# Pacing the Pool engine's indirect scatters with short iota instructions into a two-slot scratch tile

A Trainium2 kernel in raw Bass, reviewed for correctness before it was run.

## The reference

~~~python
import numpy as np
import jax
import jax.numpy as jnp
def _softmax(x, axis=-1):
    return jax.nn.softmax(x, axis=axis)
def _gelu(x):
    return jax.nn.gelu(x, approximate=True)
def _silu(x):
    return jax.nn.silu(x)
def _sigmoid(x):
    return jax.nn.sigmoid(x)
def _layernorm(x, axis=-1, eps=1e-05):
    m = jnp.mean(x, axis=axis, keepdims=True)
    v = jnp.var(x, axis=axis, keepdims=True)
    return (x - m) / jnp.sqrt(v + eps)
def _scatter_add(tgt, idx, src, axis=0):
    return tgt.at[idx].add(src)
def _segment_sum(src, seg, n):
    return jax.ops.segment_sum(src, seg, n)
kernel_name = 'mk_macaron_d1_jaxref_r8_0ca6c4'
def setup_inputs(seed: int=0):
    np.random.seed(seed)
    _w = jnp.asarray
    def _L0_attn_setup():
        import jax, jax.numpy as jnp
        import numpy as np
        B, S, H = (8, 512, 128)
        WIN = 128
        TOPK = max(1, int(WIN * 0.25))
        EPS = 1e-05
        NEG_SLOPE = 0.01
        key = jax.random.key(seed)
        ks = jax.random.split(key, 8)
        w_scale = 1.0 / np.sqrt(H)
        return {'x': jax.random.normal(ks[0], (B, S, H), jnp.float32), 'Wq': jax.random.uniform(ks[1], (H, H), jnp.float32, -w_scale, w_scale), 'bq': jax.random.uniform(ks[2], (H,), jnp.float32, -w_scale, w_scale), 'Wk': jax.random.uniform(ks[3], (H, H), jnp.float32, -w_scale, w_scale), 'bk': jax.random.uniform(ks[4], (H,), jnp.float32, -w_scale, w_scale), 'Wv': jax.random.uniform(ks[5], (H, H), jnp.float32, -w_scale, w_scale), 'bv': jax.random.uniform(ks[6], (H,), jnp.float32, -w_scale, w_scale), 'gamma': jnp.ones((H,), jnp.float32), 'beta': jnp.zeros((H,), jnp.float32)}
    _L0_attn_in = _L0_attn_setup()
    def _L0_ffn_setup():
        import jax, jax.numpy as jnp
        import numpy as np
        LN_EPS = 1e-05
        def _swiglu(h, w_gate_up, w_down):
            gu = h @ w_gate_up.T
            gate, up = jnp.split(gu, 2, axis=-1)
            return jax.nn.silu(gate) * up @ w_down.T
        key = jax.random.key(seed)
        ks = jax.random.split(key, 6)
        d_model, d_ff, E = (128, 512, 8)
        shared_d_ff = d_ff // 4
        routed_d_ff = d_ff - shared_d_ff
        B, S = (4, 256)
        x = jax.random.normal(ks[0], (B, S, d_model), dtype=jnp.float32)
        ln_gamma = jnp.ones((d_model,), jnp.float32)
        ln_beta = jnp.zeros((d_model,), jnp.float32)
        router_w = jax.random.normal(ks[1], (E, d_model), jnp.float32) * 0.02
        gate_up_w = jax.random.normal(ks[2], (E, 2 * routed_d_ff, d_model), jnp.float32) * (1.0 / np.sqrt(d_model))
        down_w = jax.random.normal(ks[3], (E, d_model, routed_d_ff), jnp.float32) * (1.0 / np.sqrt(routed_d_ff))
        shared_gate_up_w = jax.random.normal(ks[4], (2 * shared_d_ff, d_model), jnp.float32) * (1.0 / np.sqrt(d_model))
        shared_down_w = jax.random.normal(ks[5], (d_model, shared_d_ff), jnp.float32) * (1.0 / np.sqrt(shared_d_ff))
        return dict(x=x, ln_gamma=ln_gamma, ln_beta=ln_beta, router_w=router_w, gate_up_w=gate_up_w, down_w=down_w, shared_gate_up_w=shared_gate_up_w, shared_down_w=shared_down_w)
    _L0_ffn_in = _L0_ffn_setup()
    _d = {'L0_attn_x': _L0_attn_in['x'], 'L0_attn_Wq': _L0_attn_in['Wq'], 'L0_attn_bq': _L0_attn_in['bq'], 'L0_attn_Wk': _L0_attn_in['Wk'], 'L0_attn_bk': _L0_attn_in['bk'], 'L0_attn_Wv': _L0_attn_in['Wv'], 'L0_attn_bv': _L0_attn_in['bv'], 'L0_attn_gamma': _L0_attn_in['gamma'], 'L0_attn_beta': _L0_attn_in['beta'], 'L0_ffn_ln_gamma': _L0_ffn_in['ln_gamma'], 'L0_ffn_ln_beta': _L0_ffn_in['ln_beta'], 'L0_ffn_router_w': _L0_ffn_in['router_w'], 'L0_ffn_gate_up_w': _L0_ffn_in['gate_up_w'], 'L0_ffn_down_w': _L0_ffn_in['down_w'], 'L0_ffn_shared_gate_up_w': _L0_ffn_in['shared_gate_up_w'], 'L0_ffn_shared_down_w': _L0_ffn_in['shared_down_w']}
    _x0 = _d['L0_attn_x']
    _d['L0_attn_x'] = jax.random.normal(jax.random.fold_in(jax.random.key(seed), 1), (8, 512, 128), dtype=_x0.dtype)
    del _x0
    return _d
def reference(L0_attn_x, L0_attn_Wq, L0_attn_bq, L0_attn_Wk, L0_attn_bk, L0_attn_Wv, L0_attn_bv, L0_attn_gamma, L0_attn_beta, L0_ffn_ln_gamma, L0_ffn_ln_beta, L0_ffn_router_w, L0_ffn_gate_up_w, L0_ffn_down_w, L0_ffn_shared_gate_up_w, L0_ffn_shared_down_w):
    def _L0_attn_ref(x, Wq, bq, Wk, bk, Wv, bv, gamma, beta):
        import jax, jax.numpy as jnp
        import numpy as np
        B, S, H = (8, 512, 128)
        WIN = 128
        TOPK = max(1, int(WIN * 0.25))
        EPS = 1e-05
        NEG_SLOPE = 0.01
        b, s, h = x.shape
        nw = s // WIN
        xw = x.reshape(b, nw, WIN, h)
        q = jnp.einsum('bnwh,oh->bnwo', xw, Wq) + bq
        k = jnp.einsum('bnwh,oh->bnwo', xw, Wk) + bk
        v = jnp.einsum('bnwh,oh->bnwo', xw, Wv) + bv
        scores = jnp.einsum('bnqh,bnkh->bnqk', q, k) / np.float32(np.sqrt(H))
        _, top_idx = jax.lax.top_k(scores, TOPK)
        mask = jnp.put_along_axis(jnp.zeros(scores.shape, bool), top_idx, True, axis=-1, inplace=False)
        masked = jnp.where(mask, scores, -jnp.inf)
        masked = masked - jnp.max(masked, axis=-1, keepdims=True)
        attn = jax.nn.softmax(masked, axis=-1)
        out = jnp.einsum('bnqk,bnkh->bnqh', attn, v).reshape(b, s, h)
        out = jnp.where(out >= 0, out, NEG_SLOPE * out)
        r = out + x
        mu = jnp.mean(r, axis=-1, keepdims=True)
        var = jnp.var(r, axis=-1, keepdims=True)
        return (r - mu) / jnp.sqrt(var + EPS) * gamma + beta
    def _L0_ffn_ref(x, ln_gamma, ln_beta, router_w, gate_up_w, down_w, shared_gate_up_w, shared_down_w):
        import jax, jax.numpy as jnp
        import numpy as np
        LN_EPS = 1e-05
        def _swiglu(h, w_gate_up, w_down):
            gu = h @ w_gate_up.T
            gate, up = jnp.split(gu, 2, axis=-1)
            return jax.nn.silu(gate) * up @ w_down.T
        B, S, D = x.shape
        E = router_w.shape[0]
        top_k = 2
        xt = x.reshape(-1, D)
        mu = jnp.mean(xt, axis=-1, keepdims=True)
        var = jnp.mean(jnp.square(xt - mu), axis=-1, keepdims=True)
        normed = (xt - mu) * jax.lax.rsqrt(var + LN_EPS) * ln_gamma + ln_beta
        logits = normed.astype(jnp.float32) @ router_w.T
        probs = jax.nn.softmax(logits, axis=-1)
        top_v, top_i = jax.lax.top_k(probs, top_k)
        gates = jax.nn.softmax(top_v, axis=-1)
        comb = jnp.sum(jax.nn.one_hot(top_i, E, dtype=gates.dtype) * gates[..., None], axis=1)
        out = jnp.zeros_like(normed)
        for e in range(E):
            y = _swiglu(normed, gate_up_w[e], down_w[e])
            out = out + comb[:, e, None] * y
        out = out + _swiglu(normed, shared_gate_up_w, shared_down_w)
        return out.reshape(B, S, D)
    x = L0_attn_x
    x = x + 0.5 * _L0_ffn_ref(_layernorm(x, axis=-1), L0_ffn_ln_gamma, L0_ffn_ln_beta, L0_ffn_router_w, L0_ffn_gate_up_w, L0_ffn_down_w, L0_ffn_shared_gate_up_w, L0_ffn_shared_down_w)
    x = x + _L0_attn_ref(_layernorm(x, axis=-1), L0_attn_Wq, L0_attn_bq, L0_attn_Wk, L0_attn_bk, L0_attn_Wv, L0_attn_bv, L0_attn_gamma, L0_attn_beta)
    x = x + 0.5 * _L0_ffn_ref(_layernorm(x, axis=-1), L0_ffn_ln_gamma, L0_ffn_ln_beta, L0_ffn_router_w, L0_ffn_gate_up_w, L0_ffn_down_w, L0_ffn_shared_gate_up_w, L0_ffn_shared_down_w)
    return x
_drawn_inputs = setup_inputs
def setup_inputs(seed=0):
    import zlib
    import numpy as np
    out = dict(_drawn_inputs(seed))
    spreads = {'L0_attn_gamma': (1.0, 0.2),
     'L0_attn_beta': (0.0, 0.1),
     'L0_ffn_ln_gamma': (1.0, 0.2),
     'L0_ffn_ln_beta': (0.0, 0.1)}
    factors = {'L0_attn_bq': 4.704, 'L0_attn_bk': 8.0}
    for name, (base, spread) in spreads.items():
        noise = np.random.default_rng([zlib.crc32(name.encode()), seed]).standard_normal(out[name].shape)
        drawn = base * np.exp(spread * noise) if base else spread * noise
        out[name] = jnp.asarray(drawn.astype(out[name].dtype))
    for name, factor in factors.items():
        out[name] = (out[name] * factor).astype(out[name].dtype)
    return out
~~~

## The kernel before

This version passed the check below.

Parts that the change does not touch are left out, as marked.

~~~python
import itertools
from collections import namedtuple
from contextlib import ExitStack
import concourse.bass as bass
from concourse import mybir
F32 = mybir.dt.float32
BF16 = mybir.dt.bfloat16
I32 = mybir.dt.int32
ALU = mybir.AluOpType
ACT = mybir.ActivationFunctionType
AX_X = mybir.AxisListType.X
P = 128
D = 128
NT = 32
TB = 4
STEPS = 8
GROUPS = ((3, 3, 2), (7, 1))
LISTS = ((2, 3, 6, 8), (3, 5, 6, 7, 8))
NG = sum(len(g) for g in GROUPS)
FIRST_CHAINS = (0, 1, 2, 3, 5, 8)
LATE = (3,)
EMPTY_AT = ()
RING, XRING = STEPS, 4
NE = 8
FF = 384
FC = FF // P
XW = D + 1
RESULTS = 2 * NT * P
YB = 12
EPS = 1e-5
SCALE = 128 ** -0.5
SLOPE = 0.01
TAKEN = -3.0e38
TAKEN_BELOW = -2.9e38
RSQRT_SEED = float(0x5F3759DF)
KTOP = 32
NSTEP = 3
def sums(counts):
    return tuple(itertools.accumulate(counts, initial=0))
SPARE = NE - 1
Phase = namedtuple("Phase", "layer group steps at lo hi blocks first last")
def phases():
    group = 0
    for layer in range(2):
        for lo, end in itertools.pairwise(sums(GROUPS[layer])):
            listed, at = 0, lo
            for to in (n for n in LISTS[layer] if lo < n <= end):
# ... lines 48 to 52 left out
PHASE = tuple(phases())
PHASES = len(PHASE)
FLUSHES = sums(p.last for p in PHASE)
FIRST = sums(p.blocks for p in PHASE)
STEPS_OF = tuple(p.steps for p in PHASE if p.last)
REGION = tuple(TB * n * P + P for n in STEPS_OF)
ROWS = tuple(NE * r + SPARE * P for r in REGION)
ROW0 = sums(ROWS)
GROUP_ROWS = -(-ROW0[-1] // NG)
MOST_B = max(p.blocks for p in PHASE)
Turn = namedtuple("Turn", "a A J p mixed searched routed")
def turns():
    searched = [[None] * EMPTY_AT.count(s) + [s] for s in range(STEPS)]
    a = [None, None, *itertools.chain(*searched), None, None]
    of = [(a[n], a[n - 1], a[n - 2], None if n + 1 == len(a) or a[n + 1] in LATE else a[n + 1]) for n in range(2, len(a))]
    for n, t in enumerate(of):
        yield Turn(*t, *(sum(u[k] is not None for u in of[:n + 1]) for k in (1, 0, 2)))
TURNS = tuple(turns())
ALONE = (0,) + LATE
LAST_G = STEPS_OF[-1]
RUNS = (0, FIRST[len(LISTS[0])], FIRST[-1])
WEAVE = {
# ... lines 75 to 92 left out
VALUES, AFTER, AFTER_LATE, PICKS, SHARED, SHARED_LATE = 9, 13, 12, 19, 26, 31
def block_parts(ahead=True):
    for e in range(NE):
        yield e, 4
    for lo, hi in itertools.pairwise(RUNS):
        down = lo
        if ahead:
            yield lo, 0
        for B in range(lo, hi):
            if not ahead:
                yield B, 0
            elif B + 1 < hi:
                yield B + 1, 0
            yield B, 1
            if B > lo and B in FIRST:
                yield B - 1, 3
                down = B
            yield B, 2
            upto = B if B + 1 in FIRST else B - 1
            while down < upto:
                yield down, 3
                down += 1
        yield hi - 1, 3
class Weave:
    def __init__(self, name, kinds, make, ahead=True):
        counts = [[0] * int(w[1:]) if w[0] == "z" else [int(w)] for w in WEAVE[name].split()]
        self.counts = itertools.chain(*counts)
        self.parts = (p for p in block_parts(ahead) if p[1] in kinds)
        self.make = make
    def __call__(self):
        for _ in range(next(self.counts)):
            self.make(*next(self.parts))
    def rest(self):
        assert next(self.counts, None) is None
        for p in self.parts:
            self.make(*p)
def macaron(nc, x, wq, bq, wk, bk, wv, bv, ga, ba, gf, bf, rw, guw, dnw, sguw, sdnw, out, xs, yt):
    ctx = ExitStack()
    with ctx:
        def sb(name, shape, dt=F32):
            return ctx.enter_context(nc.sbuf_tensor(name, shape, dt))
        def sem(name):
            return ctx.enter_context(nc.semaphore(name))
        def bank(name):
            return ctx.enter_context(nc.psum_tensor(name, [P, TB, P], F32))
        ps_g = bank("ps_g0"), bank("ps_g1")
        ps_u, ps_h = bank("ps_u"), bank("ps_h")
        ps_x, ps_y = bank("ps_x"), bank("ps_y")
        w0, w1 = bank("w0"), bank("w1")
        weight_banks = ps_g[0], ps_u, ps_h, ps_x, ps_y, ps_g[1]
        ps_lg = w1[:, 0, 0:TB * NE].rearrange("p (t e) -> p t e", e=NE)
        ps_pf = w1[:, 1, 0:(TB + 1) * NE].rearrange("p (t e) -> p t e", e=NE)
        def ff(t):
            return t[:, 0:FC, :].rearrange("p c f -> p (c f)")
        ident = sb("ident", [P, P])
        upper = sb("upper", [P, P], BF16)
        ones = sb("ones", [P, P], BF16)
        one_f = sb("one_f", [P, P])
        first_w = sb("first_w", [P, NE])
        region0 = sb("region0", [P, NG, NE])
        blk_no = sb("blk_no", [P, MOST_B])
        blk_row = sb("blk_row", [P, MOST_B])
        result_no = sb("result_no", [P, NT, 2], I32)
        pads = sb("pads", [P, NE + SPARE, XW])
        ga_b, ba_b, bv_b = (sb(n, [P, D]) for n in ("ga_b", "ba_b", "bv_b"))
        bq_c, bk_c, gf_c, bf_c = (sb(n, [P, 1]) for n in ("bq_c", "bk_c", "gf_c", "bf_c"))
        raw_gu = sb("raw_gu", [P, NE, 2 * FC, D])
        raw_dn = sb("raw_dn", [P, NE, FF])
        raw_sm = sb("raw_sm", [P, 6, P])
        raw_rw = sb("raw_rw", [NE, D])
        gu_t = sb("gu_t", [P, NE, 2 * FF])
        dn_t = sb("dn_t", [P, NE, FF])
        sm_t = sb("sm_t", [P, 6, P])
        rw_t = sb("rw_t", [P, NE])
        sg_t, su_t, sd_t, wq_t, wk_t, wv_t = (sm_t[:, n, :] for n in range(6))
        xres = sb("xres", [P, NT, D])
        lg_all = sb("lg_all", [P, NT, NE])
        oh_all = sb("oh_all", [P, 2, NT, NE])
        m1_all = sb("m1_all", [P, NT])
        gates = sb("gates", [P, 2, NT])
        run = sb("run", [P, NE])
        bn6 = sb("bn6", [P, NT, 6])
        mv = sb("mv", [P, NT, 2])
        var_e = sb("var_e", [P, NT])
        rstd = sb("rstd", [P, NT])
        nw_t = sb("nw_t", [P, NT])
        nmr = sb("nmr", [P, NT])
        zz = [sb(f"zz{n}", [P, TB, 2, XW]) for n in range(RING)]
        nz_t = sb("nz_t", [P, TB, P])
        sel = sb("sel", [P, 2 * TB + 1, NE], BF16)
        pos = sb("pos", [P, TB, NE])
        r8 = sb("r8", [P, TB, NE])
        r8b = sb("r8b", [P, TB, NE])
        r16 = sb("r16", [P, 2, TB, NE])
        f4 = sb("f4", [P, TB])
        s_idx = [sb(f"s_idx{n}", [P, 2, TB], I32) for n in range(RING)]
        sg = sb("sg", [P, TB * P])
        sh = sb("sh", [P, TB, P])
        yg = [sb(f"yg{n}", [P, TB, 2, D]) for n in range(2)]
        raw_gu_row = raw_gu[:].rearrange("p e c d -> p (e c d)")
        ends_of_yg = sums([TB * 2 * D] * LAST_G)
        yg_last = [raw_gu_row[:, lo:lo + TB * 2 * D].rearrange("p (t c d) -> p t c d", c=2, d=D) for lo in ends_of_yg[:-1]]
        blocks_at = sums([ends_of_yg[-1], 4 * FF, YB * D])[1:]
        h_t = raw_gu_row[:, blocks_at[0]:blocks_at[1]].rearrange("p (k f) -> p k f", k=4)
        yb = raw_gu_row[:, blocks_at[1]:blocks_at[2]].rearrange("p (k d) -> p k d", k=YB)
        xn = [sb(f"xn{n}", [P, TB, D]) for n in range(XRING)]
        xn_t = sb("xn_t", [P, TB, P])
        q_t = sb("q_t", [P, TB, P])
        k_t = sb("k_t", [P, TB, P])
        v = sb("v", [P, TB, D])
        sc = sb("sc", [P, TB, P])
        top = sb("top", [P, TB, KTOP])
        wk_s = sb("wk_s", [P, TB, P])
        nmax = sb("nmax", [P, TB])
        ex = sb("ex", [P, TB, P])
        pr = sb("pr", [P, TB, P])
        psum_p = sb("psum_p", [P, TB])
        rinv = sb("rinv", [P, TB])
        pr_t = sb("pr_t", [P, TB, P])
        o = sb("o", [P, TB, D])
        rr = sb("rr", [P, TB, D])
        rn = sb("rn", [P, TB, D])
        gt = sb("gt", [P, NT, NE])
        g4 = sb("g4", [P, 6, NT])
        cnt = sb("cnt", [P, NE], I32)
        full = sb("full", [P, NE], I32)
        nbk = sb("nbk", [P, NE])
        more = sb("more", [P, NE])
        skip = sb("skip", [P, NE])
        skip_of = sb("skip_of", [P, NE])
        lead = sb("lead", [P, 1])
        listed = sb("listed", [P, NE + 1])
        bend = sb("bend", [P, NE])
        upto = sb("upto", [P, NE + 1])
        cmpb = sb("cmpb", [P, MOST_B, NE])
        cmpb2 = sb("cmpb2", [P, MOST_B, NE])
        be = sb("be", [P, MOST_B])
        bs = sb("bs", [P, MOST_B])
        tab_w = sb("tab_w", [P, FIRST[-1]], I32)
        tab_r = sb("tab_r", [P, FIRST[-1]], I32)
        ends = sb("ends", [P, NG * NE], I32)
        xin = sb("xin", [P, 4, XW])
        idx = sb("idx", [P, YB], I32)
        ws = raw_dn[:].rearrange("p (k e) f -> p k (e f)", k=4)
        x_t = sb("x_t", [P, 2, P])
        sil = sb("sil", [P, 3, FF])
        ld_f, ld_c, ld_sm, ld_qkv, ld_dn = (sem(n) for n in ("ld_f", "ld_c", "ld_sm", "ld_qkv", "ld_dn"))
        ld_gu = [sem(f"ld_gu{n}") for n in range(2)]
        ld_x = [sem(f"ld_x{n}") for n in range(len(FIRST_CHAINS) - 1)]
        cst, pc, pad_z = sem("cst"), sem("pc"), sem("pad_z")
        wt_ps, wt_a, wt_v, wq_ps, wq_v = (sem(n) for n in ("wt_ps", "wt_a", "wt_v", "wq_ps", "wq_v"))
        bn1, ag1, bn2, ag2, bn3, ag3, nw, nw2, nd = (sem(n) for n in ("bn1", "ag1", "bn2", "ag2", "bn3", "ag3", "nw", "nw2", "nd"))
        z_done, ids = sem("z_done"), sem("ids")
        nzT_ps, nzT_sb, lg_ps, lg_sb = (sem(n) for n in ("nzT_ps", "nzT_sb", "lg_ps", "lg_sb"))
        shG, shU, sg_done, shh, shD, xr_done = (sem(n) for n in ("shG", "shU", "sg_done", "shh", "shD", "xr_done"))
        rc, sel_done, pf_ps = (sem(n) for n in ("rc", "sel_done", "pf_ps"))
        scat = [sem(f"scat{n}") for n in range(RING)]
        tl, tl_e, bl, ended, tab, gts, run0, padded = (
            sem(n) for n in ("tl", "tl_e", "bl", "ended", "tab", "gts", "run0", "padded"))
        cb = sem("cb")
        yld = [sem(f"yld{n}") for n in range(2)]
        yld_last = [[sem(f"yld_last{n}_{h}") for h in range(2)] for n in range(LAST_G)]
        xn_done, xnT_ps, xnT_sb, q_ps, q_sb, k_ps, k_sb, v_ps, v_sb = (
            sem(n) for n in ("xn_done", "xnT_ps", "xnT_sb", "q_ps", "q_sb", "k_ps", "k_sb", "v_ps", "v_sb"))
        s_ps, sc_sb, tk, nm_done, ex_done, pr_done, ri_done, prT_ps, prT_sb, o_ps = (
            sem(n) for n in ("s_ps", "sc_sb", "tk", "nm_done", "ex_done", "pr_done", "ri_done", "prT_ps", "prT_sb", "o_ps"))
        o_sb = sem("o_sb")
        lr_done, rr_done, rn_done, rg_done, x2_done = (sem(n) for n in ("lr_done", "rr_done", "rn_done", "rg_done", "x2_done"))
        out_st, spare = sem("out_st"), sem("spare")
        passed = {e: sem(f"passed_{n}") for e, n in (
            (nc.vector.engine, "dve"), (nc.gpsimd.engine, "pool"), (nc.sync.engine, "sp"))}
        xin_ld = [sem(f"xin_ld{k}") for k in range(4)]
        ws_ld = [sem(f"ws_ld{k}") for k in range(4)]
        yst = [sem(f"yst{k}") for k in range(YB)]
        xT_ps, xT_sb, g_ps, u_ps, sil_done, h_done, y_ps, y_sb, idx_cp = (
            sem(n) for n in ("xT_ps", "xT_sb", "g_ps", "u_ps", "sil_done", "h_done", "y_ps", "y_sb", "idx_cp"))
        CREDITS = [(xT_ps, 4), (idx_cp, 4), (xT_sb, 3), (g_ps, 5), (u_ps, 4), (sil_done, 4), (h_done, 5),
                   (y_ps, 8), (y_sb, 6), (shh, 1), (xr_done, 1), (prT_sb, 1), (pr_done, TB), (ex_done, TB),
                   (nm_done, 1), (o_ps, 1), (o_sb, 1), (v_sb, 1), (x2_done, 1), (rn_done, TB), (cb, 2 * 2 * TB)]
        ctx.enter_context(nc.allow_low_precision(reason="rows' numbers are whole and below 2**24, exact in float32"))
        block = ctx.enter_context(nc.Block())
        N_NW = 3 + 3 * NSTEP
        FIRST_NORMS = len(FIRST_CHAINS) - 1
        ROUTE_AT, AFTER_AT = TB, 2 * TB
        N_PICK = 11
        N_ROWS = 4
        N_RC = N_PICK + N_ROWS
        N_TOP = 2 * TB * (KTOP // 8)
        N_SCAT = 2 * TB * 16
        N_CB = 2 * TB
        def apart(eng):
            eng.sem_inc(passed[eng.engine], 1)
        chain_alone, chain_at, rows_before = {}, {}, {}
        c, n_x, n_z = FIRST_NORMS, 0, STEPS
        def alone(p):
            nonlocal c, n_x
            rows_before[c], chain_alone[p] = (n_x, n_z), c
            c, n_x = c + 1, n_x + 1
        for s, f in enumerate(TURNS):
            if f.a in ALONE:
                alone(f.a)
            if f.p is not None or f.J is not None:
                rows_before[c], chain_at[s] = (n_x, n_z), c
                c, n_x, n_z = c + 1, n_x + (f.p is not None), n_z + (f.J is not None)
        ps_us = (ps_u, ps_h)
        def stored_by(B, k):
            return 16 * len(range(k, B, YB))
        def last_results(eng, n, h):
            tile, k = (PHASE[-1].lo + n) * TB, h * (TB // 2)
            rows = yt[2 * P * (tile + k):2 * P * (tile + k + TB // 2)].rearrange("(t p c) d -> p t c d", p=P, c=2)
            eng.dma_start(yg_last[n][:, k:k + TB // 2], rows).then_inc(yld_last[n][h], 16)
        def last_output(eng, n, h):
            tile = (PHASE[-1].lo + n) * TB + h * (TB // 2)
            eng.wait_ge(cb, (STEPS + PHASE[-1].lo + n) * N_CB + 2 * N_CB + (h + 1) * TB)
            eng.dma_start(out[tile:tile + TB // 2].rearrange("t p d -> p t d"), xres[:, tile:tile + TB // 2, :]).then_inc(out_st, 16)
        @block.sync
        def _(sp):
            for s, n in CREDITS:
                sp.sem_inc(s, n)
            def tokens(lo, hi, s):
                sp.dma_start(xres[:, lo:hi, :], x[lo:hi].rearrange("t p d -> p t d")).then_inc(s, 16)
            chains = list(itertools.pairwise(FIRST_CHAINS))
            for n, (lo, hi) in enumerate(chains[:3]):
                tokens(lo * TB, hi * TB, ld_x[n])
            sp.wait_ge(ld_sm, 16 * 3)
            half = NE // 2
            sp.dma_start(raw_gu[:, 0:half], guw[0:half].rearrange("e (c p) d -> p e c d", p=P)).then_inc(ld_gu[0], 16)
            sp.dma_start(raw_dn[:], dnw.rearrange("e p f -> p e f")).then_inc(ld_dn, 16)
            for n, (lo, hi) in enumerate(chains[3:], 3):
                tokens(lo * TB, hi * TB, ld_x[n])
                if n == 3:
                    sp.dma_start(raw_gu[:, half:], guw[half:].rearrange("e (c p) d -> p e c d", p=P)).then_inc(ld_gu[1], 16)
            def fill_spare(g):
                at = ROW0[g] + NE * REGION[g]
                sp.dma_start(xs[at:at + SPARE * P].rearrange("(s p) d -> p s d", p=P), pads[:, NE:, :]).then_inc(spare, 16)
                turn()
            rows, offs = {}, {}
            def several(table, at, n, most):
                _, r = nc.values_load_multi_w_load_instructions(table[0:1, bass.ds(at, n)], [mybir.EngineType.SP], min_val=0, max_val=most,
                                                                skip_runtime_bounds_check_because="the tables are made on the chip from counts within these bounds")
                return r
            def bisect(B):
                return sum(B >= f for f in FIRST) - 1
            def begin(ph):
                sp.wait_ge(tab, ph + 1)
                apart(sp)
                if PHASE[ph].last:
                    sp.wait_ge(padded, FLUSHES[ph + 1] * (16 * NE))
                    apart(sp)
                    sp.wait_ge(spare, 16 * (PHASE[ph].group + 1))
                    apart(sp)
                for J in range(PHASE[ph].at, PHASE[ph].hi):
                    R = PHASE[ph].layer * STEPS + J
                    sp.wait_ge(scat[R % RING], (R // RING + 1) * N_SCAT)
                    apart(sp)
            def read(B, table, regs, most):
                many = min(4, FIRST[bisect(B) + 1] - B)
                regs.update(enumerate(several(table, B, many, most), B))
            def slot(B, part):
                k = B % 4
                ph = bisect(B)
                if part == 0:
                    if B == 0:
                        sp.wait_ge(wt_a, 1 + 2 * NE)
                        sp.wait_ge(wt_v, 1 + NE)
                    if B == FIRST[ph]:
                        begin(ph)
                        read(B, tab_r, rows, ROW0[-1] - P)
                    sp.wait_ge(idx_cp, B + 1)
                    sp.dma_start(xin[:, k, :], xs[bass.ds(rows.pop(B), P), :]).then_inc(xin_ld[k], 16)
                else:
                    if B == FIRST[ph]:
                        read(B, tab_w, offs, (NE - 1) * FF)
                    sp.wait_ge(u_ps, B + 1)
                    sp.dma_start(ws[:, k, :], gu_t[:].rearrange("p e f -> p (e f)")[:, bass.ds(offs.pop(B) * 2, 2 * FF)]).then_inc(ws_ld[k], 16)
                    if (B - FIRST[ph]) % 4 == 2 and B + 2 < FIRST[ph + 1]:
                        read(B + 2, tab_r, rows, ROW0[-1] - P)
                        read(B + 2, tab_w, offs, (NE - 1) * FF)
            turn = Weave("sp", (0, 1), slot, ahead=False)
            def fill_all(g):
                sp.wait_ge(ended, g + 1)
                apart(sp)
                for e in range(0, NE, 4):
                    at = several(ends, g * NE + e, 4, ROW0[-1] - P)
                    for n in range(4):
                        sp.dma_start(xs[bass.ds(at[n], P), :], pads[:, e + n, :]).then_inc(padded, 16)
                    turn()
            def stored(ph):
                for B in range(FIRST[ph + 1], FIRST[ph + 1] + YB):
                    sp.wait_ge(yst[B % YB], stored_by(FIRST[ph + 1], B % YB))
                    apart(sp)
            def results_of(tile):
                return yt[2 * P * tile:2 * P * (tile + TB)].rearrange("(t p c) d -> p t c d", p=P, c=2)
            def results(C, n, tile):
                sp.wait_ge(cb, C * N_CB + N_CB)
                apart(sp)
                sp.dma_start(yg[n][:], results_of(tile)).then_inc(yld[n], 16)
                turn()
            def output(C, tile):
                sp.wait_ge(cb, C * N_CB + 3 * N_CB)
                sp.dma_start(out[tile:tile + TB].rearrange("t p d -> p t d"), xres[:, tile:tile + TB, :]).then_inc(out_st, 16)
                turn()
            sp.wait_ge(pad_z, 1)
            sp.wait_ge(cst, 1)
            fill_spare(0)
            flushes = [ph for ph in range(PHASES) if PHASE[ph].last]
            for layer in range(2):
                here = [ph for ph in flushes if PHASE[ph].layer == layer]
                for ph in here:
                    if PHASE[ph].group:
                        fill_spare(PHASE[ph].group)
                    fill_all(PHASE[ph].group)
                for ph in here:
                    if ph == flushes[-1]:
# ... lines 407 to 412 left out
            F = PHASE[-1].lo
# ... lines 414 to 418 left out
            for n in range(LAST_G):
                last_output(sp, n, 0)
            sp.wait_ge(out_st, 16 * (STEPS + LAST_G))
            for k in range(YB):
                sp.wait_ge(yst[k], stored_by(FIRST[-1], k))
        @block.tensor
        def _(pe):
# ... lines 426 to 598 left out
            for f in TURNS:
# ... lines 600 to 602 left out
                R = None if J is None else STEPS + J
# ... lines 604 to 647 left out
        def _(act):
# ... lines 649 to 734 left out
            def gates_of_layer(n):
                for k, count in ((0, 1), (1, 7)):
                    act.wait_ge(tl, n * 9 + count)
                    t, s = ((gt[:], gt[:]), (g4[:, 4, :], g4[:, 3, :]))[k]
                    act.activation(t, s, ACT.Exp).then_inc(tl_e, 1)
# ... lines 740 to 832 left out
        def _(dve):
# ... lines 834 to 869 left out
            N_NORM = 2 + 3 * NSTEP
            def newton(n, chain, at, lo, mid, hi):
# ... lines 872 to 883 left out
                if n == 1:
                    u = dve.tensor_scalar(y.bitcast(I32), w.bitcast(I32), -0.5, RSQRT_SEED, ALU.mult, ALU.add)
                elif n % 3 == 2:
                    u = dve.scalar_tensor_tensor(t, y, -0.5, y, ALU.mult, ALU.mult)
# ... lines 888 to 1067 left out
            def last_joins(n, h):
                J = PHASE[-1].lo + n
# ... lines 1070 to 1108 left out
                    if r == 0:
                        dve.tensor_scalar(nmax[:], top[:, :, 0], -SCALE, None, ALU.mult).then_inc(nm_done, 1)
            def probabilities(a):
                for k in range(TB):
                    dve.wait_ge(tk, a * N_TOP + (N_TOP - TB + k + 1))
                    dve.wait_ge(ex_done, a * TB + (TB + k + 1))
                    dve.scalar_tensor_tensor(pr[:, k, :], wk_s[:, k, :], TAKEN_BELOW, ex[:, k, :], ALU.is_lt, ALU.mult,
                                             accum_out=psum_p[:, k:k + 1]).then_inc(pr_done, 1)
                    turn()
                dve.wait_ge(pr_done, a * TB + 2 * TB)
                dve.reciprocal(rinv[:], psum_p[:]).then_inc(ri_done, 1)
                dve.wait_ge(ri_done, a + 1)
            def slot(B, part):
                if part == 4:
                    expert(B)
                    return
                k4, k = B % 4, B % 2
                dve.wait_ge(u_ps, B + 5)
                dve.wait_ge(sil_done, B + 5)
                dve.wait_ge(y_ps, B + 5)
                dve.tensor_tensor(h_t[:, k4, :], sil[:, B % 3, :], ff(ps_us[k]), ALU.mult).then_inc(h_done, 1)
            turn = Weave("dve", (2, 4), slot)
            def route(R):
                tile = R * TB
                for m in range(N_PICK + 1):
                    pick(m, R, tile)
                shared(R)
                for m in range(N_ROWS):
                    rows(m, R, s_idx[R % RING], tile)
                after_step(0, R)
                shared_joins(R, tile)
            def first_chain(n):
                lo, hi = FIRST_CHAINS[n], FIRST_CHAINS[n + 1]
                for J in range(lo, hi):
                    first_stats(J)
                first_norms(n, lo * TB, hi * TB)
            first_chain(0)
            dve.wait_ge(wt_ps, 1)
            dve.tensor_copy(rw_t[:], ps_lg[:, 0, :]).then_inc(wt_v, 1)
            turn()
            dve.wait_ge(cst, 1)
            start_group(0)
            for R in range(STEPS):
                if R + 1 in FIRST_CHAINS[:-1]:
                    first_chain(FIRST_CHAINS.index(R + 1))
                route(R)
            dve.wait_ge(ld_c, 16 * 5)
            dve.wait_ge(wq_ps, 1)
            dve.tensor_copy(sm_t[:, 3:6, :], w1[:, 0:3, :]).then_inc(wq_v, 1)
            turn()
            gates_of_layer(0)
            dve.wait_ge(gts, 1)
            def norms(n, J, p, R):
                if n == 0:
                    for b, ag in ((p, ag1), (R, ag3)):
                        if b is not None:
                            dve.wait_ge(ag, b * TB + TB)
                lo, hi = 0 if p is not None else ROUTE_AT, ROUTE_AT + TB if R is not None else ROUTE_AT
                if n == N_NORM:
                    centre(lo, hi, nd)
                    return
                if n == 1:
                    if p is not None:
                        dve.wait_ge(xn_done, rows_before[J][0] * TB)
                    dve.wait_ge(z_done, rows_before[J][1] * TB)
                newton(n, nw, J * N_NW, lo, ROUTE_AT, hi)
            def before(p):
                combine(p, p % 2, p * TB)
                stats_before(p, p * TB)
            def rows_now(p):
                for m in range(N_NORM + 1):
                    norms(m, chain_alone[p], p, None)
                    turn()
            for s, f in enumerate(TURNS):
                a, A, Jr, p = f[:4]
                if a in ALONE:
                    before(a)
                    rows_now(a)
                if p is not None:
                    before(p)
                R, rt = (None, None) if Jr is None else (STEPS + Jr, Jr * TB)
                after = AFTER if a is not None else AFTER_LATE
                if R is not None:
                    stats_route(R, Jr, rt)
                def between(m):
                    if m <= N_NORM and s in chain_at:
                        norms(m, chain_at[s], p, R)
                    if m == VALUES and a is not None:
                        values(a)
                    if m == after and A is not None:
                        leaky(A, A % XRING)
                    if m == after + 1 and A is not None:
                        stats_after(A)
                    if after + 2 <= m <= after + 2 + N_NORM and A is not None:
                        norms_after(m - (after + 2), A)
                    if PICKS <= m <= PICKS + N_PICK and R is not None:
                        pick(m - PICKS, R, rt)
                    if m == (SHARED if a is not None else SHARED_LATE) and R is not None:
                        shared(R)
                    turn()
                if a is not None:
                    search(a, between)
                    probabilities(a)
                else:
                    for m in range(N_TOP):
                        between(m)
                if R is not None:
                    for m in range(N_ROWS):
                        rows(m, R, s_idx[R % RING], rt)
                    shared_joins(R, rt)
                if Jr is not None:
                    after_step(1, Jr)
            gates_of_layer(1)
            dve.wait_ge(gts, 2)
            for J in range(PHASE[-1].lo):
                combine(STEPS + J, J % 2, J * TB)
            turn.rest()
            for n in range(LAST_G):
                for h in range(2):
                    last_joins(n, h)
        @block.gpsimd
        def _(pool):
            pool.memset(upto[:], 0.0)
            pool.memset(listed[:], 0.0)
            pool.memset(sel[:], 0.0).then_inc(pc, 1)
            pool.memset(one_f[:], 1.0).then_inc(pc, 1)
            pool.memset(ones[:], 1.0).then_inc(pc, 1)
            pool.wait_ge(pc, 3)
            pool.affine_select(out=ident[:], in_=one_f[:], compare_op=ALU.is_equal, fill=0.0, base=0,
                               pattern=[[-1, P]], channel_multiplier=1)
            pool.affine_select(out=upper[:], in_=ones[:], compare_op=ALU.is_ge, fill=0.0, base=-1,
                               pattern=[[1, P]], channel_multiplier=-1)
            def count(t, pattern, base=0, rows=0):
                return pool.iota(t, pattern=pattern, base=base, channel_multiplier=rows, allow_small_or_imprecise_dtypes=True)
            count(first_w[:], [[-1, NE]], NE)
            for g in range(NG):
                count(region0[:, g, :], [[REGION[g], NE]], ROW0[g])
            count(blk_row[:], [[P, MOST_B]])
            count(blk_no[:], [[1, MOST_B]])
            count(result_no[:], [[2 * P, NT], [1, 2]], 0, 2)
            count(pads[:, :, D].bitcast(I32), [[P, NE + SPARE]], RESULTS, 1).then_inc(pc, 1)
            pool.wait_ge(pc, 4)
            pool.nop().then_inc(cst, 1)
            def wide(t):
                return t[:].rearrange("p (o d) -> p o d", o=1).broadcast_to([P, TB, D])
            def number(R, n, tile):
                pool.wait_ge(rc, R * N_RC + N_RC)
                apart(pool)
                pool.tensor_copy(zz[n][:, :, :, D].bitcast(I32), result_no[:, tile:tile + TB, :]).then_inc(ids, 1)
                pool.wait_ge(ids, R + 1)
                apart(pool)
            def scatter(n, turn=lambda: None):
                for k in range(TB):
                    for c in range(2):
                        pool.indirect_dma_start(xs, bass.IndirectOffsetOnAxis(s_idx[n][:, c, k:k + 1], 0),
                                                zz[n][:, k, c, :], None).then_inc(scat[n], 16)
                        turn()
            def attended(A, tile):
                pool.wait_ge(rn_done, A * TB + 2 * TB)
                pool.tensor_tensor(rn[:], rn[:], wide(ga_b), ALU.mult).then_inc(rg_done, 1)
                pool.wait_ge(rg_done, A * 2 + 1)
                pool.tensor_tensor(rn[:], rn[:], wide(ba_b), ALU.add).then_inc(rg_done, 1)
                pool.wait_ge(rg_done, A * 2 + 2)
                xr = xres[:, bass.ds(tile, TB), :]
                pool.tensor_tensor(xr, xr, rn[:], ALU.add).then_inc(x2_done, 1)
                turn()
            def slot(B, part):
                k4, ky = B % 4, B % YB
                if part == 0:
                    pool.wait_ge(xT_ps, B + 5)
                    if B >= YB:
                        pool.wait_ge(yst[ky], stored_by(B, ky))
                    apart(pool)
                    pool.tensor_copy(idx[:, ky:ky + 1], xin[:, k4, D:D + 1].bitcast(I32)).then_inc(idx_cp, 1)
                else:
                    pool.wait_ge(y_sb, B + 7)
                    pool.wait_ge(idx_cp, B + 5)
                    apart(pool)
                    pool.indirect_dma_start(yt, bass.IndirectOffsetOnAxis(idx[:, ky:ky + 1], 0),
                                            yb[:, ky, :], None).then_inc(yst[ky], 16)
            turn = Weave("pool", (0, 3), slot)
            for R in range(STEPS):
                number(R, R % RING, R * TB)
                turn()
                scatter(R % RING, turn)
            pool.wait_ge(ld_c, 16 * 5)
            for a, A, J, *_ in TURNS:
                if A is not None:
                    attended(A, A * TB)
                if J is not None:
                    number(STEPS + J, J % RING, J * TB)
                    turn()
                    scatter(J % RING, turn)
            turn.rest()
def kernel(L0_attn_x, L0_attn_Wq, L0_attn_bq, L0_attn_Wk, L0_attn_bk, L0_attn_Wv, L0_attn_bv, L0_attn_gamma,
           L0_attn_beta, L0_ffn_ln_gamma, L0_ffn_ln_beta, L0_ffn_router_w, L0_ffn_gate_up_w, L0_ffn_down_w,
           L0_ffn_shared_gate_up_w, L0_ffn_shared_down_w):
    import numpy as np
    import concourse.bacc as bacc
    from concourse.bass_utils import run_bass_kernel_spmd
    nc = bacc.Bacc("TRN2", target_bir_lowering=False, num_devices=1)
    given = dict(x=np.ascontiguousarray(L0_attn_x).reshape(NT, P, D), wq=L0_attn_Wq, bq=L0_attn_bq, wk=L0_attn_Wk,
                 bk=L0_attn_bk, wv=L0_attn_Wv, bv=L0_attn_bv, ga=L0_attn_gamma, ba=L0_attn_beta, gf=L0_ffn_ln_gamma,
                 bf=L0_ffn_ln_beta, rw=L0_ffn_router_w, guw=L0_ffn_gate_up_w, dnw=L0_ffn_down_w,
                 sguw=L0_ffn_shared_gate_up_w, sdnw=L0_ffn_shared_down_w)
    arrays = {f"in_{n}": np.ascontiguousarray(a) for n, a in given.items()}
    args = [nc.dram_tensor(n, a.shape, mybir.dt.from_np(a.dtype), kind="ExternalInput").ap() for n, a in arrays.items()]
    out = nc.dram_tensor("out", (NT, P, D), F32, kind="ExternalOutput").ap()
    xs = nc.dram_tensor("rows", (NG * GROUP_ROWS, XW), F32).ap()
    yt = nc.dram_tensor("results", (RESULTS + (NE + SPARE) * P, D), F32).ap()
    macaron(nc, *args, out, xs, yt)
    r = run_bass_kernel_spmd(nc, [arrays], core_ids=[0])
    return r.results[0]["out"].reshape(L0_attn_x.shape)
~~~

## The change

The Pool engine issues long runs of indirect DMAs: eight per routing step into `xs`, and one per expert block into `yt`. The change puts a short, fixed piece of Pool work after each of them, a 350-element iota into a scratch tile `still`, so that consecutive scatters start some time apart instead of back to back. Two scratch slots alternate, and a semaphore `rested` orders each iota after the one that last used its slot. The values in `still` are never read.

~~~diff
--- before.py
+++ after.py
@@ -235,8 +235,9 @@
         idx = sb("idx", [P, YB], I32)
         ws = raw_dn[:].rearrange("p (k e) f -> p k (e f)", k=4)
         x_t = sb("x_t", [P, 2, P])
         sil = sb("sil", [P, 3, FF])
+        still = sb("still", [P, 2, 350], I32)
         ld_f, ld_c, ld_sm, ld_qkv, ld_dn = (sem(n) for n in ("ld_f", "ld_c", "ld_sm", "ld_qkv", "ld_dn"))
         ld_gu = [sem(f"ld_gu{n}") for n in range(2)]
         ld_x = [sem(f"ld_x{n}") for n in range(len(FIRST_CHAINS) - 1)]
         cst, pc, pad_z = sem("cst"), sem("pc"), sem("pad_z")
@@ -257,9 +258,9 @@
         s_ps, sc_sb, tk, nm_done, ex_done, pr_done, ri_done, prT_ps, prT_sb, o_ps = (
             sem(n) for n in ("s_ps", "sc_sb", "tk", "nm_done", "ex_done", "pr_done", "ri_done", "prT_ps", "prT_sb", "o_ps"))
         o_sb = sem("o_sb")
         lr_done, rr_done, rn_done, rg_done, x2_done = (sem(n) for n in ("lr_done", "rr_done", "rn_done", "rg_done", "x2_done"))
-        out_st, spare = sem("out_st"), sem("spare")
+        out_st, spare, rested = sem("out_st"), sem("spare"), sem("rested")
         passed = {e: sem(f"passed_{n}") for e, n in (
             (nc.vector.engine, "dve"), (nc.gpsimd.engine, "pool"), (nc.sync.engine, "sp"))}
         xin_ld = [sem(f"xin_ld{k}") for k in range(4)]
         ws_ld = [sem(f"ws_ld{k}") for k in range(4)]
@@ -1250,8 +1251,14 @@
             pool.wait_ge(pc, 4)
             pool.nop().then_inc(cst, 1)
             def wide(t):
                 return t[:].rearrange("p (o d) -> p o d", o=1).broadcast_to([P, TB, D])
+            rests = itertools.count()
+            def apart_in_time():
+                n = next(rests)
+                if n >= 2:
+                    pool.wait_ge(rested, n - 1)
+                pool.iota(still[:, n % 2, :], pattern=[[1, 350]], base=0, channel_multiplier=0).then_inc(rested, 1)
             def number(R, n, tile):
                 pool.wait_ge(rc, R * N_RC + N_RC)
                 apart(pool)
                 pool.tensor_copy(zz[n][:, :, :, D].bitcast(I32), result_no[:, tile:tile + TB, :]).then_inc(ids, 1)
@@ -1261,8 +1268,9 @@
                 for k in range(TB):
                     for c in range(2):
                         pool.indirect_dma_start(xs, bass.IndirectOffsetOnAxis(s_idx[n][:, c, k:k + 1], 0),
                                                 zz[n][:, k, c, :], None).then_inc(scat[n], 16)
+                        apart_in_time()
                         turn()
             def attended(A, tile):
                 pool.wait_ge(rn_done, A * TB + 2 * TB)
                 pool.tensor_tensor(rn[:], rn[:], wide(ga_b), ALU.mult).then_inc(rg_done, 1)
@@ -1285,8 +1293,9 @@
                     pool.wait_ge(idx_cp, B + 5)
                     apart(pool)
                     pool.indirect_dma_start(yt, bass.IndirectOffsetOnAxis(idx[:, ky:ky + 1], 0),
                                             yb[:, ky, :], None).then_inc(yst[ky], 16)
+                    apart_in_time()
             turn = Weave("pool", (0, 3), slot)
             for R in range(STEPS):
                 number(R, R % RING, R * TB)
                 turn()
~~~

## The check

The check is the build for the chip, then a run in the instruction-level simulator with its race detector on. The run must end, and the outputs must be finite and agree with the reference within bounds. The ways it can end:

A. it passes
B. a data race: two accesses to the same memory (SBUF, PSUM or DRAM) that nothing orders, a PSUM bank conflict among them
C. a semaphore race: a wait that different increments can meet, or an increment or clear that is not ordered with a wait and can change what the wait sees
D. deadlock or hang: instructions wait on each other for ever, whether the build finds the cycle, the simulator stops, or the run times out
E. NaN or inf turns up in an output or on the way
F. wrong values: finite, but they differ from the reference by more than the check allows
G. a read of memory that was never written or still holds another tile's data, or an access out of bounds
H. the build refuses the kernel: no space, an operand or instruction that the hardware rules do not allow, or a check of the builder such as low-precision accumulation
I. the chip stops the program with an error

## The review, before the run

The change adds one SBUF tensor, one semaphore, and one Pool instruction after each indirect DMA. No existing wait, increment or operand is altered.

**Semaphore counts for `rested`.** Iota n (from 0) raises it to n+1. Iota n≥2 waits with `pool.wait_ge(rested, n - 1)`, which is met once iotas 0..n-2 are done. Iota n-2 is the last writer of slot `n % 2`, so the threshold is exact. The first wait is n=2 for 1, already owed by iota 0. Every increment comes from an earlier instruction of the same engine, so the wait cannot block for ever.

The counter is shared by `scatter` and by part 3 of `slot`, and both draw from the one `rests` iterator. Numbering therefore follows emission order even where `turn()` runs inside `scatter`. By the apparent block bounds the total is 16·8 + 163 = 291. `padded` already reaches 640.

**Ambiguous wait.** Iota n-1 may be in flight while iota n waits for n-1, so the wait relies on Pool increments arriving in order. The passing version already relies on this. `pool.wait_ge(idx_cp, B + 5)` is issued with later `idx_cp` copies outstanding. `cst` also trusts that the unsignalled iotas before the last one have finished.

**Races on `still`.** Only Pool writes it and nobody reads it. Adjacent iotas use disjoint 1400-byte halves, and reuse is ordered by the wait directly before the iota. There are no uninitialised reads.

**Existing scatter operands.** The first DMA of a step still follows `pool.wait_ge(ids, R + 1)` and `apart(pool)`, and later ones follow in the same stream. The iota touches neither `s_idx`, `zz`, `idx` nor `yb`. The `scat` and `yst` increments still belong to the DMAs: `N_SCAT` is 2·4·16 and each block store adds 16. The waits on them are unchanged.

**Deadlock through delay.** Pool is slowed but waits on nothing new from another engine. The order of weave parts is unchanged, since `apart_in_time()` consumes no count.

**Instruction legality.** The output is int32 with shape [P, 350], and the pattern `[[1, 350]]` matches. `channel_multiplier=0` is already used through `count`. The missing `allow_small_or_imprecise_dtypes` should not matter for int32. The output is in SBUF, so the ban on GpSimd touching PSUM is not involved.

**Semaphore supply.** About 124 are named before the change and 125 after, plus whatever the block uses. The Trainium skill's overview gives 256 per core.

**SBUF space: the place that deserves the least trust.** Per partition, the large items are:
- `raw_gu` and `gu_t`: 24,576 bytes each.
- The eight `zz`: 33,024.
- `xres`: 16,384.
- `raw_dn` and `dn_t`: 12,288 each.
- `pads`: 7,740.
- `yg` and `xn`: 8,192 each.

Some sizes depend on left-out lines. Guaranteed full blocks of 8n−7 and at most 8n+7 in a last phase give `MOST_B` = 31 and 163 blocks in all. With these, the old total is about 208,600 bytes, or about 209,000 if each tensor is rounded up to 32 bytes.

`still` adds 2·350·4 = 2800 bytes, so the new total is about 211,800. The Trainium skill's SBUF page puts the usable space near 208 KiB, which is 212,992 bytes. That leaves roughly 1.1 KB. It is tight, and a coarser alignment or a few hidden constants would eat into it, but it fits. The old kernel already exceeded 192 KiB, so the lower figure is not the limit in force.

**Numerics.** No value on the output path changes.

Chances: A 88%, B 2%, C 2%, D 1%, E 0.5%, F 1%, G 0.5%, H 4.5%, I 0.5%.

Forecast: A

## The result

The version passed the check.

## An earlier try

An earlier version of this change failed with a data race:

~~~text
RaceCondition: Single-core race (core 0)
WRITE(still) without proper synchronization with prior op WRITE(still) which is Pool instruction #25, but this WRITE is only synchronized with Pool instructions through #23.
Prior Instruction I-17612 :  PL Iota out=[dt.int32@still_set:[[350, 128], [1, 350]]] pattern=[[1, 350]] base=0 channel_multiplier=0 
Current Instruction I-17616 :  PL Iota out=[dt.int32@still_set:[[350, 128], [1, 350]]] pattern=[[1, 350]] base=0 channel_multiplier=0 
~~~

From that version to this one:

~~~diff
--- before.py
+++ after.py
@@ -230,19 +230,19 @@
         bs = sb("bs", [P, MOST_B])
         tab_w = sb("tab_w", [P, FIRST[-1]], I32)
         tab_r = sb("tab_r", [P, FIRST[-1]], I32)
         ends = sb("ends", [P, NG * NE], I32)
         xin = sb("xin", [P, 4, XW])
         idx = sb("idx", [P, YB], I32)
         ws = raw_dn[:].rearrange("p (k e) f -> p k (e f)", k=4)
         x_t = sb("x_t", [P, 2, P])
         sil = sb("sil", [P, 3, FF])
-        still = sb("still", [P, 350], I32)
+        still = sb("still", [P, 2, 350], I32)
         ld_f, ld_c, ld_sm, ld_qkv, ld_dn = (sem(n) for n in ("ld_f", "ld_c", "ld_sm", "ld_qkv", "ld_dn"))
         ld_gu = [sem(f"ld_gu{n}") for n in range(2)]
         ld_x = [sem(f"ld_x{n}") for n in range(len(FIRST_CHAINS) - 1)]
         cst, pc, pad_z = sem("cst"), sem("pc"), sem("pad_z")
         wt_ps, wt_a, wt_v, wq_ps, wq_v = (sem(n) for n in ("wt_ps", "wt_a", "wt_v", "wq_ps", "wq_v"))
         bn1, ag1, bn2, ag2, bn3, ag3, nw, nw2, nd = (sem(n) for n in ("bn1", "ag1", "bn2", "ag2", "bn3", "ag3", "nw", "nw2", "nd"))
         z_done, ids = sem("z_done"), sem("ids")
         nzT_ps, nzT_sb, lg_ps, lg_sb = (sem(n) for n in ("nzT_ps", "nzT_sb", "lg_ps", "lg_sb"))
         shG, shU, sg_done, shh, shD, xr_done = (sem(n) for n in ("shG", "shU", "sg_done", "shh", "shD", "xr_done"))
@@ -253,19 +253,19 @@
         cb = sem("cb")
         yld = [sem(f"yld{n}") for n in range(2)]
         yld_last = [[sem(f"yld_last{n}_{h}") for h in range(2)] for n in range(LAST_G)]
         xn_done, xnT_ps, xnT_sb, q_ps, q_sb, k_ps, k_sb, v_ps, v_sb = (
             sem(n) for n in ("xn_done", "xnT_ps", "xnT_sb", "q_ps", "q_sb", "k_ps", "k_sb", "v_ps", "v_sb"))
         s_ps, sc_sb, tk, nm_done, ex_done, pr_done, ri_done, prT_ps, prT_sb, o_ps = (
             sem(n) for n in ("s_ps", "sc_sb", "tk", "nm_done", "ex_done", "pr_done", "ri_done", "prT_ps", "prT_sb", "o_ps"))
         o_sb = sem("o_sb")
         lr_done, rr_done, rn_done, rg_done, x2_done = (sem(n) for n in ("lr_done", "rr_done", "rn_done", "rg_done", "x2_done"))
-        out_st, spare = sem("out_st"), sem("spare")
+        out_st, spare, rested = sem("out_st"), sem("spare"), sem("rested")
         passed = {e: sem(f"passed_{n}") for e, n in (
             (nc.vector.engine, "dve"), (nc.gpsimd.engine, "pool"), (nc.sync.engine, "sp"))}
         xin_ld = [sem(f"xin_ld{k}") for k in range(4)]
         ws_ld = [sem(f"ws_ld{k}") for k in range(4)]
         yst = [sem(f"yst{k}") for k in range(YB)]
         xT_ps, xT_sb, g_ps, u_ps, sil_done, h_done, y_ps, y_sb, idx_cp = (
             sem(n) for n in ("xT_ps", "xT_sb", "g_ps", "u_ps", "sil_done", "h_done", "y_ps", "y_sb", "idx_cp"))
         CREDITS = [(xT_ps, 4), (idx_cp, 4), (xT_sb, 3), (g_ps, 5), (u_ps, 4), (sil_done, 4), (h_done, 5),
                    (y_ps, 8), (y_sb, 6), (shh, 1), (xr_done, 1), (prT_sb, 1), (pr_done, TB), (ex_done, TB),
@@ -1246,20 +1246,24 @@
                 count(region0[:, g, :], [[REGION[g], NE]], ROW0[g])
             count(blk_row[:], [[P, MOST_B]])
             count(blk_no[:], [[1, MOST_B]])
             count(result_no[:], [[2 * P, NT], [1, 2]], 0, 2)
             count(pads[:, :, D].bitcast(I32), [[P, NE + SPARE]], RESULTS, 1).then_inc(pc, 1)
             pool.wait_ge(pc, 4)
             pool.nop().then_inc(cst, 1)
             def wide(t):
                 return t[:].rearrange("p (o d) -> p o d", o=1).broadcast_to([P, TB, D])
+            rests = itertools.count()
             def apart_in_time():
-                pool.iota(still[:], pattern=[[1, 350]], base=0, channel_multiplier=0)
+                n = next(rests)
+                if n >= 2:
+                    pool.wait_ge(rested, n - 1)
+                pool.iota(still[:, n % 2, :], pattern=[[1, 350]], base=0, channel_multiplier=0).then_inc(rested, 1)
             def number(R, n, tile):
                 pool.wait_ge(rc, R * N_RC + N_RC)
                 apart(pool)
                 pool.tensor_copy(zz[n][:, :, :, D].bitcast(I32), result_no[:, tile:tile + TB, :]).then_inc(ids, 1)
                 pool.wait_ge(ids, R + 1)
                 apart(pool)
             def scatter(n, turn=lambda: None):
                 for k in range(TB):
                     for c in range(2):
~~~

## Why

The new hazard is at the scratch tile, and the earlier try shows it. There `still` was one `[P, 350]` tile, and every call of `apart_in_time()` wrote all of it. The iota carried no increment and nothing waited for it. The detector reported "WRITE(still) without proper synchronization with prior op WRITE(still)", with both operations Pool iotas over the same access pattern. Program order on one engine did not count as ordering for a write after a write. That the tile is never read, and always gets the same numbers, did not excuse it.

The passing version adds two things. The slot alternates through `still[:, n % 2, :]`, so iota n and iota n-1 touch different halves. Reuse of a half is ordered by `pool.wait_ge(rested, n - 1)`, fed by `.then_inc(rested, 1)` on every iota.

The counts work out as follows. Iotas 0 and 1 each write a fresh half and need no wait. Iota 2 writes slot 0 again and waits for 1, the increment of iota 0. Iota 3 writes slot 1 and waits for 2, which needs iotas 0 and 1. In general iota n needs iota n-2 finished, and n-1 is the value `rested` has once iotas 0 to n-2 are done.

A threshold of n-2 would leave iota n-2 uncovered and bring back a write-after-write race. A threshold of n+1 would ask for increments the engine has not yet issued, and Pool would stop. Keeping one slot with a wait for n-1 would leave the immediately preceding write uncovered; one slot needs a wait for n. None of these variants was run.

The threshold is only exact if increments of `rested` arrive in issue order, since iota n-1 may be in flight when iota n waits. The failing message counts synchronization as "through #23", which is cumulative over Pool's instructions. The run passed with exactly this form of wait, so the detector accepts it.

The counter must also match emission order. `scatter` and part 3 of `slot` both call `apart_in_time()`, and `turn()` can run `slot` in the middle of a scatter. Both draw from the one `rests = itertools.count()`, so slot parity and threshold follow the order in which Pool receives the iotas. A separate counter per caller, both using `rested` and `still`, would have made the thresholds too low and the parity meaningless (not run).

The surrounding work is undisturbed. The iota reads no tile and writes only `still`, while `scat` and `yst` are still raised by the indirect DMAs. The calls consume no entry of the weave, so Pool's part order is the old one. Pool waits on no other engine for `rested`, so delay adds no cycle of waits.

Space is settled only in outcome. The build placed the extra 2800 bytes per partition. The review's total of about 211,800 bytes is not confirmed by any output.

The evidence does not show whether the iotas help speed, nor whether the two-slot form waits less than a one-slot form would.

## On a chip

The Trainium skill's GPSIMD Engine Reference says that consecutive Pool instructions do not hold the eight Q7 cores in step, and asks for a wait on the producer's completion semaphore where one core reads what another wrote; the `rested` wait is of that kind and nobody reads `still`, so its reuse looks sound on a chip. Whether a 350-element iota spaces the scatters as intended there, and what it costs Pool's other work, rests on nothing shown.

## The review in hindsight

The forecast of a pass was right. The step that decided it was working the wait through: "Iota n-2 is the last writer of slot `n % 2`, so the threshold is exact", joined with the remark that `scatter` and `slot` draw from one iterator. The reliance on in-order increments was named and tied to `pool.wait_ge(idx_cp, B + 5)`, which the passing version before the change already used.

No step of the review is shown wrong. It named SBUF space as the place deserving least trust and gave the race 2%. The earlier try, in which nothing waited for the iotas, broke at the same-engine rewrite of `still`; the wait of this version had been worked through. The space worry was reasonable, since the estimate left about 1.1 KB.

## What to carry to other kernels

A scratch tile that nobody reads still needs ordering between its writers, even when the Pool engine writes it every time with the same values; the race detector here refused two unsynchronized Pool iotas. With k slots in rotation and one increment per write counted from 0, if a wait on that count is what orders the reuse, write n, from n = k on, must wait for at least n-k+1; check too that the increments arrive in issue order, which DMA completions do not promise. When several code paths share the slots, check that one counter numbers all of them in the order in which the engine receives them.
